# A change to a kernel

A Trainium2 kernel in raw Bass. Each change is traced through the code before it is run; then its result is given, and at the end why.

## The reference

~~~python
import numpy as np
import jax
import jax.numpy as jnp
def _softmax(x, axis=-1):
    return jax.nn.softmax(x, axis=axis)
def _gelu(x):
    return jax.nn.gelu(x, approximate=True)
def _silu(x):
    return jax.nn.silu(x)
def _sigmoid(x):
    return jax.nn.sigmoid(x)
def _layernorm(x, axis=-1, eps=1e-05):
    m = jnp.mean(x, axis=axis, keepdims=True)
    v = jnp.var(x, axis=axis, keepdims=True)
    return (x - m) / jnp.sqrt(v + eps)
def _scatter_add(tgt, idx, src, axis=0):
    return tgt.at[idx].add(src)
def _segment_sum(src, seg, n):
    return jax.ops.segment_sum(src, seg, n)
kernel_name = 'mk_macaron_d1_jaxref_r8_966a44'
def setup_inputs(seed: int=0):
    np.random.seed(seed)
    _w = jnp.asarray
    def _L0_attn_setup():
        import jax, jax.numpy as jnp
        import numpy as np
        HIDDEN = 256
        KEY_DIM = 256
        NUM_HEADS = 16
        EPS = 1e-05
        def rms_norm(x, w, eps=EPS):
            ms = jnp.mean(x * x, axis=-1, keepdims=True)
            return x * jax.lax.rsqrt(ms + eps) * w
        key = jax.random.key(seed)
        ks = jax.random.split(key, 6)
        bound = 1.0 / np.sqrt(HIDDEN)
        x = jax.random.normal(ks[0], (2, 256, HIDDEN), dtype=jnp.float32)
        rms_w = jnp.ones((HIDDEN,), dtype=jnp.float32)
        Wq = jax.random.uniform(ks[1], (HIDDEN, KEY_DIM), jnp.float32, -bound, bound)
        Wk = jax.random.uniform(ks[2], (HIDDEN, KEY_DIM), jnp.float32, -bound, bound)
        Wv = jax.random.uniform(ks[3], (HIDDEN, KEY_DIM), jnp.float32, -bound, bound)
        Wo = jax.random.uniform(ks[4], (KEY_DIM, HIDDEN), jnp.float32, -bound, bound)
        return {'x': x, 'rms_w': rms_w, 'Wq': Wq, 'Wk': Wk, 'Wv': Wv, 'Wo': Wo}
    _L0_attn_in = _L0_attn_setup()
    def _L0_ffn_setup():
        import jax, jax.numpy as jnp
        import numpy as np
        B, S, D, FF, E = (4, 256, 256, 1024, 2)
        key = jax.random.key(seed)
        k0, k1, k2, k3, k4 = jax.random.split(key, 5)
        s = 0.02
        return {'hidden_states': jax.random.normal(k0, (B, S, D), jnp.float32), 'gate_w': jax.random.normal(k1, (E, D), jnp.float32) * s, 'w_gate': jax.random.normal(k2, (E, FF, D), jnp.float32) * s, 'w_up': jax.random.normal(k3, (E, FF, D), jnp.float32) * s, 'w_down': jax.random.normal(k4, (E, D, FF), jnp.float32) * s}
    _L0_ffn_in = _L0_ffn_setup()
    _d = {'L0_attn_x': _L0_attn_in['x'], 'L0_attn_rms_w': _L0_attn_in['rms_w'], 'L0_attn_Wq': _L0_attn_in['Wq'], 'L0_attn_Wk': _L0_attn_in['Wk'], 'L0_attn_Wv': _L0_attn_in['Wv'], 'L0_attn_Wo': _L0_attn_in['Wo'], 'L0_ffn_gate_w': _L0_ffn_in['gate_w'], 'L0_ffn_w_gate': _L0_ffn_in['w_gate'], 'L0_ffn_w_up': _L0_ffn_in['w_up'], 'L0_ffn_w_down': _L0_ffn_in['w_down']}
    _x0 = _d['L0_attn_x']
    _d['L0_attn_x'] = jax.random.normal(jax.random.fold_in(jax.random.key(seed), 1), (8, 512, 256), dtype=_x0.dtype)
    del _x0
    return _d
def reference(L0_attn_x, L0_attn_rms_w, L0_attn_Wq, L0_attn_Wk, L0_attn_Wv, L0_attn_Wo, L0_ffn_gate_w, L0_ffn_w_gate, L0_ffn_w_up, L0_ffn_w_down):
    def _L0_attn_ref(x, rms_w, Wq, Wk, Wv, Wo):
        import jax, jax.numpy as jnp
        import numpy as np
        HIDDEN = 256
        KEY_DIM = 256
        NUM_HEADS = 16
        EPS = 1e-05
        def rms_norm(x, w, eps=EPS):
            ms = jnp.mean(x * x, axis=-1, keepdims=True)
            return x * jax.lax.rsqrt(ms + eps) * w
        B, S, _ = x.shape
        residual = x
        xn = rms_norm(x, rms_w)
        q = (xn @ Wq).reshape(B, S, NUM_HEADS, KEY_DIM // NUM_HEADS)
        k = (xn @ Wk).reshape(B, S, NUM_HEADS, KEY_DIM // NUM_HEADS)
        v = (xn @ Wv).reshape(B, S, NUM_HEADS, KEY_DIM // NUM_HEADS)
        scale = 1.0 / jnp.sqrt(jnp.float32(KEY_DIM))
        scores = jnp.einsum('bshd,bthd->bhst', q, k) * scale
        causal = jnp.tril(jnp.ones((S, S), dtype=bool))
        scores = jnp.where(causal[None, None], scores, -jnp.inf)
        probs = jax.nn.softmax(scores, axis=-1)
        out = jnp.einsum('bhst,bthd->bshd', probs, v).reshape(B, S, KEY_DIM)
        return out @ Wo + residual
    def _L0_ffn_ref(hidden_states, gate_w, w_gate, w_up, w_down):
        import jax, jax.numpy as jnp
        import numpy as np
        B, S, D, FF, E = (4, 256, 256, 1024, 2)
        b, s, d = hidden_states.shape
        x = hidden_states.reshape(-1, d)
        logits = x @ gate_w.T
        probs = jax.nn.softmax(logits.astype(jnp.float32), axis=-1)
        sel = jnp.argmax(probs, axis=-1)
        top_w = jnp.take_along_axis(probs, sel[:, None], axis=-1)
        onehot = jax.nn.one_hot(sel, gate_w.shape[0], dtype=x.dtype)
        g = jnp.einsum('td,efd->etf', x, w_gate)
        u = jnp.einsum('td,efd->etf', x, w_up)
        h = jax.nn.silu(g) * u
        y = jnp.einsum('etf,edf->etd', h, w_down)
        out = jnp.einsum('etd,te->td', y, onehot * top_w)
        return out.reshape(b, s, d)
    x = L0_attn_x
    x = x + 0.5 * _L0_ffn_ref(_layernorm(x, axis=-1), L0_ffn_gate_w, L0_ffn_w_gate, L0_ffn_w_up, L0_ffn_w_down)
    x = x + _L0_attn_ref(_layernorm(x, axis=-1), L0_attn_rms_w, L0_attn_Wq, L0_attn_Wk, L0_attn_Wv, L0_attn_Wo)
    x = x + 0.5 * _L0_ffn_ref(_layernorm(x, axis=-1), L0_ffn_gate_w, L0_ffn_w_gate, L0_ffn_w_up, L0_ffn_w_down)
    return x
_drawn_inputs = setup_inputs
def setup_inputs(seed=0):
    import zlib
    import numpy as np
    out = dict(_drawn_inputs(seed))
    spreads = {'L0_attn_rms_w': (1.0, 0.6)}
    factors = {'L0_attn_Wq': 8.0,
     'L0_attn_Wk': 8.0,
     'L0_attn_Wv': 2.836,
     'L0_attn_Wo': 2.777,
     'L0_ffn_gate_w': 5.196,
     'L0_ffn_w_gate': 3.817,
     'L0_ffn_w_up': 3.774,
     'L0_ffn_w_down': 3.773}
    for name, (base, spread) in spreads.items():
        noise = np.random.default_rng([zlib.crc32(name.encode()), seed]).standard_normal(out[name].shape)
        drawn = base * np.exp(spread * noise) if base else spread * noise
        out[name] = jnp.asarray(drawn.astype(out[name].dtype))
    for name, factor in factors.items():
        out[name] = (out[name] * factor).astype(out[name].dtype)
    return out
~~~

## The kernel

This version passes the check below. Parts that the changes do not touch are left out, as marked.

~~~python
from contextlib import ExitStack
import concourse.bass as bass
from concourse import mybir
F32 = mybir.dt.float32
F32R = mybir.dt.float32r
BF16 = mybir.dt.bfloat16
F16 = mybir.dt.float16
I32 = mybir.dt.int32
ALU = mybir.AluOpType
ACT = mybir.ActivationFunctionType
AX = mybir.AxisListType
P = 128
B, S, D = 8, 512, 256
E, FF = 2, 1024
H = 16
HD = D // H
T = S // P
KB = D // P
FB = FF // P
EPS = 1e-5
HUGE = 3e38
QPART = [0, 1, 0, 1]
KPART = [0, 0, 1, 1]
ROWS = HD * len(QPART)
MAX_ROWS = 3
MAX_AT_ROW = ROWS + 1
VW = 2 * HD + 1
HALVES = 2
HH = H // HALVES
GROUPS = 4
HG = H // GROUPS
PAIRS = HG // 2
ATTN_EXP = 5
MAX_SCALE = 2.0**15
TWO_SCALES = 2.0**113 * (1 + 0x7800 / 2**23)
WQ, WK, WV, WO = 0, D, 2 * D, 3 * D
QF = FB // 2
WE = 2 * 2 * KB * FF
DE = 2 * FB * D
XSCALE = 2.0**11
H_SCALE = 2.0**-54
PASSES = [[("first", 0)], [("first", 1)], [("first", 2), ("first", 3)], [("first", 4), ("first", 5)], [("second", 0)],
          [("second", 1)], [("first", 6)], [("first", 7), ("second", 2)], [("second", 3), ("second", 4)],
          [("second", 5)], [("second", 6)], [("second", 7)]]
ITEMS = [(n, i, what, b) for n, batches in enumerate(PASSES) for i, (what, b) in enumerate(batches)]
ITEM_OF = {(what, b): k for k, (n, i, what, b) in enumerate(ITEMS)}
SLOTS = [T * len(batches) + 1 for batches in PASSES]
ITEM_AT, SLOT_AT = [0], [0]
# ... lines 49 to 51 left out
UNITS = [(n, s, q) for n, slots in enumerate(SLOTS) for s in range(slots) for q in range(2)]
MAX_SLOTS = max(SLOTS)
PLACES = MAX_SLOTS * P
MAX_COUNT = 2**10
XBUFS = 6
ROUTES = 4
ONES_UNIT = 8
SPARE = [u for u, (n, s, q) in enumerate(UNITS) if q == 1 and n in (0, 1, len(PASSES) - 1)]
LAST_EARLY = max(u for u in SPARE if UNITS[u][0] < 2)
FIRST_LATE = min(u for u in SPARE if UNITS[u][0] >= 2)
S_FILLS = [[(0, 3, 0)], [(1, 3, 0)], [(0, 0, 0), (0, 2, 128)], [(1, 0, 0), (1, 2, 128)], [(0, 1, 0), (1, 1, 256)]]
ST_FILLS = [[(0, 0, 0)], [(1, 0, 0)], [(0, 1, 0), (0, 3, 384)], [(1, 1, 0), (1, 3, 384)], [(0, 2, 0), (1, 2, 256)]]
KINDS = len(S_FILLS)
FILLS = KINDS * PAIRS
PARTS = B * GROUPS
PROJ = [("q", 0), ("k", 0), ("v", 0), ("v", 1), ("q", 1), ("k", 1)]
NP = len(PROJ)
GU_PIECES, DOWN_PIECES = 8, 4
PIECES = GU_PIECES + DOWN_PIECES + KB
UNIT_POINTS = 6
SLOT_POINTS = 2 * UNIT_POINTS
PASS_AT = [SLOT_POINTS * at for at in SLOT_AT[:4]] + [336, 396, 462, 522, 630, 738, 798, 865]
PART_AT = 115
PART_POINTS = 21
FILL_POINTS = PART_POINTS / 10
LEAD = 33
PAIR_LAG = 9
NORM_AT = [-40, -39.5, -38.5, -36, -34, -32.4]
RESIDUAL_AT = -33
PROJ_AT = [-30.7, -28.2, -25.7, -23.2, -20.7, -18.2]
STORE_LAG = 1.0
QK_IN_AT = [-22, -16, -14, -14]
MAX_PARTS_AT = 21.5
ROW_MAX_AT = 24
SOFTMAX_AT = 31
PV_LAG = 3
ROW_MIN_LAG = 0.0
HID_LAG = 0.0
TANH_LAG = 0.0
EXP_LAG = 0.0
GATHER_LAG = 8
UPDATE_LAG = 16
OUT_AT = [122, 123.5, 125.5, 127.5]
ROUTE_STEPS = [("l_stats", 0, 0.0), ("l_stats", 1, 0.5), ("l_rstd", 0, 1.5), ("l_norm", 0, 4.0),
               ("l_split", 0, 6.0), ("l_dlogit", 0, 6.5), ("l_exp", 0, 10.5), ("l_prefix", 0, 11.0),
               ("l_pos", 0, 11.2), ("l_coef", 0, 13.0), ("l_scatter", 0, 14.5), ("l_load", 0, 19.0)]
START_AT = {("l_stats", 0): -60, ("l_stats", 1): -59.9, ("l_rstd", 0): -59.8, ("l_norm", 0): -59.7,
            ("l_split", 0): -59.6, ("l_dlogit", 0): -56.5, ("l_exp", 0): -56.4, ("l_prefix", 0): -55.9,
            ("l_pos", 0): -55.8, ("l_coef", 0): 20, ("l_scatter", 0): -55, ("l_load", 0): -54}
MAX_AT = [-59, -58, -57, -56, -55, -54, -53, -52, -51.2, -51, -46.8, -46.6]
SCALE_AT = [-50.5, 3.9, 23]
SPLIT_AT = [-50, -49, -48, -47, -46, 1.2, 2.2, 4, 5, 7, 13, 15, 26, 28]
def part_at(p, point):
    return PART_AT + PART_POINTS * p + point
def master():
    plan = []
    def put(at, *stage):
        plan.append((at, len(plan), stage))
    for u, (n, s, q) in enumerate(UNITS):
        p = PASS_AT[n] + SLOT_POINTS * s + UNIT_POINTS * q
        if s == 0 and q == 1:
            put(p, "flags", n)
        for kb in range(KB):
            put(p + kb, "gate", u, kb)
            put(p + 2 + kb, "up", u, kb)
            put(p + 10 + kb, "down", u, kb)
# ... lines 118 to 123 left out
    for k, (n, i, what, b) in enumerate(ITEMS):
        end = PASS_AT[n] + SLOT_POINTS * SLOTS[n] + 5.2 * i
        put(end + GATHER_LAG, "y_gather", k)
        at = end + UPDATE_LAG
        if what == "first":
            at = min(at, part_at(GROUPS * b, NORM_AT[0]) - 1)
        put(at, "x_update", k)
        at = PASS_AT[n] - LEAD - PAIR_LAG * (len(PASSES[n]) - 1 - i)
        if what == "second":
            at = max(at, part_at(GROUPS * b, OUT_AT[3] + 1))
        elif b >= 2:
            put(at - 8, "x_load", b)
        for stage, part, off in ROUTE_STEPS:
# ... lines 137 to 141 left out
    for w, at in enumerate(MAX_AT):
        put(at, "w_max", w)
    for k, at in enumerate(SCALE_AT):
# ... lines 145 to 149 left out
        first = GROUPS * b
# ... lines 151 to 177 left out
    def __init__(self, eng, sem):
        self.eng, self.sem, self.n = eng, sem, 0
    def __call__(self, ins):
        self.n += 1
        ins.then_inc(self.sem, 1)
        self.eng.wait_ge(self.sem, self.n)
def macaron(nc, x, rms_w, gate_w, w_gate, w_up, w_down, w_attn, out):
    with ExitStack() as ctx:
        def sb(name, shape, dt):
            return ctx.enter_context(nc.sbuf_tensor(name, shape, dt))
        def bank(name):
            return ctx.enter_context(nc.psum_tensor(name, [P, S], F32))
        def sem(name):
            return ctx.enter_context(nc.semaphore(name))
        def sems(name, n):
            return [sem(f"{name}{i}") for i in range(n)]
        w16 = sb("w16", [P, E * WE], F16)
# ... lines 195 to 197 left out
        x_buf = [sb(f"x_buf{n}", [P, T, D], F32) for n in range(XBUFS)]
        o_buf = sb("o_buf", [P, T, D], F32)
        xn_f = sb("xn_f", [P, T, D], F32)
        xs = sb("xs", [P, T, 2, D], F16)
        x_t = [sb(f"x_t{n}", [P, 2 * KB * PLACES], F16) for n in range(2)]
        ys = [sb(f"ys{n}", [P, D], F32) for n in range(2)]
        yt = [sb(f"yt{n}", [P, T, D], F32) for n in range(2)]
        xt_hi = sb("xt_hi", [P, KB, S], F32R)
        xt_lo = sb("xt_lo", [P, KB, S], F32R)
        hid = sb("hid", [P, 2, S], F32)
# ... lines 208 to 234 left out
        tmp_pool = sb("tmp_pool", [P, 2, T], F32)
        row_min = sb("row_min", [P, 2, HG, T, T], F32)
        max_parts = sb("max_parts", [P, MAX_ROWS, HG * T], F16)
        max_rest = sb("max_rest", [P, HG, T], F32)
        max_rows = sb("max_rows", [MAX_ROWS * HG * T, P], F16)
        o_sum = sb("o_sum", [P, 2, T, HD], F32)
        recip = sb("recip", [P, 2, T], F32)
# ... lines 242 to 249 left out
        e_abs = sb("e_abs", [P, T], F32)
        prob = sb("prob", [P, T], F32)
        sel0 = [sb(f"sel0{n}", [P, T + 1], BF16) for n in range(2)]
        from_top = [sb(f"from_top{n}", [P, T], F32) for n in range(2)]
        from_top_i = sb("from_top_i", [P, T], I32)
        high_place = sb("high_place", [P, T], F32)
        place = [sb(f"place{n}", [P, T], I32) for n in range(ROUTES)]
        coef = [sb(f"coef{n}", [P, T], F32) for n in range(ROUTES)]
        low_count = [sb(f"low_count{n}", [1, 1], I32) for n in range(3)]
        w_max = sb("w_max", [P, GU_PIECES + DOWN_PIECES], F32)
        w_max1 = sb("w_max1", [P, 3], F32)
# ... lines 261 to 265 left out
        w_two16 = sb("w_two16", [1, 2], BF16)
        w_scale = sb("w_scale", [P, 3, 2], F32)
        g_scale = sb("g_scale", [P, 1], F32)
        y_scale = sb("y_scale", [P, 1], F32)
        s_scale = sb("s_scale", [P, 1], F32)
        ps_g, ps_u, ps_y = bank("ps_g"), bank("ps_u"), bank("ps_y")
        ps_w = [bank(f"ps_w{n}") for n in range(3)]
        ps_v = [bank(f"ps_v{n}") for n in range(2)]
        ps_o = [v[:, 0:2 * T * VW].rearrange("p (h i c) -> p h i c", h=2, i=T) for v in ps_v]
        qk_scratch = nc.dram_tensor("qk_scratch", [2 * HALVES, 2, HH, HD, S], F16, kind="Internal").ap()
        max_scratch = nc.dram_tensor("max_scratch", [GROUPS, MAX_ROWS * HG * T, P], F16, kind="Internal").ap()
        x_sorted = [nc.dram_tensor(f"x_sorted{n}", [PLACES, 2 * D], F16, kind="Internal").ap() for n in range(2)]
        y_sorted = [nc.dram_tensor(f"y_sorted{n}", [PLACES, D], F32, kind="Internal").ap() for n in range(2)]
        w_in = sems("w_in", PIECES)
        small_in, x_in, x_out = sem("small_in"), sems("x_in", B), sems("x_out", B)
        max_saved, max_in = sem("max_saved"), sem("max_in")
        qk_saved, qk_loaded = sems("qk_saved", HALVES), sems("qk_loaded", GROUPS)
        zeroed, scattered, xt_loaded = sems("zeroed", 2), sem("scattered"), sem("xt_loaded")
        y_saved, gathered = sems("y_saved", 2), sems("gathered", 2)
        const_ready, ones_ready, diff_ready = sem("const_ready"), sem("ones_ready"), sem("diff_ready")
        zero_ready, v_ones_ready = sem("zero_ready"), sem("v_ones_ready")
# ... lines 287 to 291 left out
        l_dlogit, l_exp, l_prefix, l_pos = sem("l_dlogit"), sem("l_exp"), sem("l_prefix"), sem("l_pos")
# ... lines 293 to 295 left out
        g_done, u_done, tanh_done = sem("g_done"), sem("u_done"), sem("tanh_done")
        gated, h_done = sem("gated"), sem("h_done")
        h_hi_done, h_lo_done = sem("h_hi_done"), sem("h_lo_done")
        down_done, y_copied, x_updated = sem("down_done"), sem("y_copied"), sem("x_updated")
        proj_done, part1_done, part2_done = sem("proj_done"), sem("part1_done"), sem("part2_done")
        min_done = sem("min_done")
        s_done, max_done, max_parts_done, mt_done, max_rows_done = (
# ... lines 303 to 307 left out
        dve_link, pool_link = sem("dve_link"), sem("pool_link")
        def flat(ap):
            return ap.rearrange("p a b -> p (a b)")
        def w_at(kind, part, kb, f):
            return ((kind * 2 + part) * KB + kb) * FF + f
        def wd_at(part, f):
            return (part * FB + f) * D
# ... lines 315 to 336 left out
        def x_of(b):
            return x_buf[b % XBUFS]
        sets = {st[1:3]: n for n, st in enumerate([st for st in order if st[0] == "transpose" and st[3] == 0])}
        bank_of, free, turns = {}, {}, [None, None, None]
        for st in order:
# ... lines 342 to 352 left out
        def lo_of(f):
            if f % KINDS == KINDS - 1:
                return lo_pool_done, f // KINDS + 1
            return lo_done, f - f // KINDS + 1
        def y_stores(n, parity):
            return 16 * ((SLOT_AT[n + 1] + 1 - parity) // 2)
        def gate_bank(u):
            return ps_v[0] if u in SPARE else ps_g
        def up_bank(u):
            return ps_v[1] if u in SPARE else ps_u
        def bank_user(u):
            same = [v for v in range(max(u - 2, 0), u) if (v in SPARE) == (u in SPARE)]
            return same[-1] if same else None
        def x_t_of(n):
            return x_t[n % 2][:, 0:2 * KB * P * SLOTS[n]].rearrange("p (c t) -> p c t", c=2 * KB)
        block = ctx.enter_context(nc.Block())
        @block.sync
        def _(sp):
            def batch_view(ap, b):
                return ap[b].rearrange("(i p) d -> p i d", p=P)
            sp.dma_start(x_of(0)[:], batch_view(x, 0)).then_inc(x_in[0], 16)
            sp.dma_start(o_buf[:, 0:E, :], gate_w.partition_broadcast(P)).then_inc(small_in, 16)
            sp.dma_start(rms_col[:], rms_w).then_inc(small_in, 16)
            def zero(n, blocks):
                for i in blocks:
                    sp.dma_start(x_sorted[n][i * P:(i + 1) * P, :], yt[0][:, 0, :].bitcast(F16)).then_inc(zeroed[n], 16)
            for w in range(PIECES):
                sp.dma_start(stage[w], raw[w]).then_inc(w_in[w], 16)
                if w == GU_PIECES // 2 - 1:
                    sp.wait_ge(zero_ready, 1)
                    zero(0, range(SLOTS[0]))
                elif w == GU_PIECES + DOWN_PIECES - 1:
                    sp.dma_start(x_of(1)[:], batch_view(x, 1)).then_inc(x_in[1], 16)
            for st in order:
                what = st[0]
                if what == "x_load":
                    b = st[1]
                    if b >= XBUFS:
                        sp.wait_ge(x_out[b - XBUFS], 16)
                    elif b >= 3:
                        sp.wait_ge(w_ready, PIECES)
                    sp.dma_start(x_of(b)[:], batch_view(x, b)).then_inc(x_in[b], 16)
                elif what == "l_load":
                    n = st[1]
                    sp.wait_ge(scattered, 64 * ITEM_AT[n + 1])
                    if n >= 2:
                        sp.wait_ge(u_done, 2 * SLOT_AT[n - 1])
                    sp.dma_start_transpose(x_t_of(n), x_sorted[n % 2][0:P * SLOTS[n], :]).then_inc(xt_loaded, 16)
                    if n == 0:
                        zero(1, range(MAX_SLOTS))
                        zero(0, range(SLOTS[0], MAX_SLOTS))
                elif what == "x_update" and ITEMS[st[1]][2] == "second":
                    k = st[1]
                    b = ITEMS[k][3]
                    sp.wait_ge(x_updated, k + 1)
                    sp.dma_start(batch_view(out, b), x_of(b)[:]).then_inc(x_out[b], 16)
                elif what == "qk_store" and PROJ[st[2]][0] != "v":
                    b, m = st[1:]
                    kind, g = PROJ[m]
                    c = "qk".index(kind)
                    sp.wait_ge(part2_done, NP * b + m + 1)
                    sp.dma_start(qk_scratch[2 * g + c].rearrange("r h d t -> (h d) r t"),
                                 qk_parts[:, c]).then_inc(qk_saved[g], 16)
                elif what == "qk_in":
                    p = st[1]
                    b, r = p // GROUPS, p % GROUPS
                    g = r * HALVES // GROUPS
                    sp.wait_ge(qk_saved[g], 32 * (b + 1))
                    if b == 0:
                        sp.wait_ge(ones_ready, 1)
                    else:
                        sp.wait_ge(st_done, FILLS * (p - GROUPS + 1))
                    to = slice(HG * r, HG * r + HG)
                    of = slice(HG * r - HH * g, HG * r - HH * g + HG)
# ... lines 427 to 432 left out
                elif what == "row_max":
                    p = st[1]
                    g = p % GROUPS
                    heads = slice(HG * g, HG * g + HG)
                    sp.wait_ge(max_rows_done, p + 1)
                    sp.dma_start(max_scratch[g], max_rows[:]).then_inc(max_saved, 16)
                    sp.wait_ge(max_saved, 16 * (p + 1))
                    sp.dma_start(qt[MAX_AT_ROW:MAX_AT_ROW + MAX_ROWS, heads].rearrange("r h t -> r (h t)"),
                                 max_scratch[g].rearrange("(r n) s -> r (n s)", r=MAX_ROWS)).then_inc(max_in, 16)
            for b in range(B):
                sp.wait_ge(x_out[b], 16)
        @block.gpsimd
        def _(pool):
            link = Links(pool, pool_link)
            pool.memset(yt[0][:, 0, :], 0.0).then_inc(zero_ready, 1)
            link(pool.memset(ident[:], 0.0))
            link(pool.affine_select(out=ident[:], in_=ident[:], compare_op=ALU.not_equal, fill=1.0,
                                    base=0, pattern=[[-1, P]], channel_multiplier=1))
# ... lines 451 to 467 left out
            for st in order:
# ... lines 469 to 476 left out
                    link(pool.tensor_scalar(l_minus_mean[:], mean, -1.0, None, ALU.mult))
                    link(pool.tensor_tensor(l_scale[:], l_tmp[:], minus_half[:], ALU.pow))
                    pool.tensor_tensor(l_shift[:], l_scale[:], l_minus_mean[:], ALU.mult).then_inc(l_rstd, 1)
                elif what == "l_split":
                    n = st[1]
                    pool.wait_ge(l_hi, n + 1)
                    pool.tensor_tensor(xs[:, :, 1, :], xn_f[:], xs[:, :, 0, :], ALU.subtract).then_inc(l_lo, 1)
                elif what == "l_scatter":
                    n = st[1]
                    pool.wait_ge(l_pos, n + 1)
                    pool.wait_ge(l_lo, n + 1)
                    p = ITEMS[n][0]
                    if p == 0:
                        pool.wait_ge(zeroed[0], 16 * SLOTS[0])
                    elif p < 3:
                        pool.wait_ge(zeroed[p % 2], 16 * MAX_SLOTS)
                    if p >= 2:
                        pool.wait_ge(xt_loaded, 16 * (p - 1))
                    for i in range(T):
                        pool.indirect_dma_start(
                            x_sorted[p % 2], bass.IndirectOffsetOnAxis(ap=place[n % ROUTES][:, i:i + 1], axis=0),
                            xs[:, i].rearrange("p a d -> p (a d)"), None).then_inc(scattered, 16)
                elif what == "y_gather":
                    n = st[1]
                    p = ITEMS[n][0]
                    for parity in range(2):
                        pool.wait_ge(y_saved[parity], y_stores(p, parity))
                    if n >= 2:
                        pool.wait_ge(x_updated, n - 1)
                    elif n == 0:
                        for parity in range(2):
                            pool.wait_ge(zeroed[parity], 16 * MAX_SLOTS)
                    for i in range(T):
                        pool.indirect_dma_start(
                            yt[n % 2][:, i, :], None, y_sorted[p % 2][0:P * SLOTS[p], :],
                            bass.IndirectOffsetOnAxis(ap=place[n % ROUTES][:, i:i + 1], axis=0)
                        ).then_inc(gathered[n % 2], 16)
                elif what == "rstd":
                    b = st[1]
# ... lines 516 to 524 left out
                    pool.tensor_scalar(res_scale[:], scales[:, 0], 1.0, None,
                                       ALU.add).then_inc(res_scale_done, 1)
                elif what == "ones":
                    pool.wait_ge(w_ready, GU_PIECES)
# ... lines 529 to 544 left out
        def _(act):
            for st in order:
# ... lines 547 to 587 left out
                elif what == "tanh":
# ... lines 589 to 593 left out
                    if u >= 2:
                        act.wait_ge(h_lo_done, 2 * u - 2)
                    act.activation(hid[:, u % 2, :], gate_bank(u)[:], ACT.Tanh, scale=g_scale[:]).then_inc(tanh_done, 1)
                elif what == "h_split":
                    u = st[1]
                    act.wait_ge(h_done, u + 1)
                    if u >= 2:
                        act.wait_ge(down_done, u - 1)
                    act.activation(h_hi[:, u % 2], hid[:, u % 2, :], ACT.Copy).then_inc(h_hi_done, 1)
                elif what == "y_out":
                    g = st[1]
                    act.wait_ge(down_done, 2 * g + 2)
                    if g >= 2:
                        act.wait_ge(y_saved[g % 2], 16 * (g // 2))
                    act.activation(ys[g % 2][:], ps_y[:, 0:D], ACT.Copy).then_inc(y_copied, 1)
                elif what == "y_store":
                    g = st[1]
                    n, s, _ = UNITS[2 * g]
                    act.wait_ge(y_copied, g + 1)
                    if s == 0 and n >= 2:
                        for parity in range(min(ITEM_AT[n - 1], 2)):
                            act.wait_ge(gathered[parity], 64 * ((ITEM_AT[n - 1] + 1 - parity) // 2))
                    act.dma_start(y_sorted[n % 2][s * P:(s + 1) * P, :], ys[g % 2][:]).then_inc(y_saved[g % 2], 16)
                elif what == "norm":
                    b = st[1]
# ... lines 619 to 673 left out
        def _(dve):
# ... lines 675 to 678 left out
            for st in order:
# ... lines 680 to 687 left out
                elif what == "w_scale":
# ... lines 689 to 713 left out
                    ins = dve.tensor_copy(w_scale[:, k], ps[:, 0:2])
                    if k == 0:
                        link(ins)
                        dve.tensor_scalar(y_scale[:], w_scale[:, 0, 0:1], w_scale[:, 0, 0:1], H_SCALE * 2.0**24,
                                          ALU.mult, ALU.mult)
                        ins = dve.tensor_scalar(g_scale[:], w_scale[:, 0, 1:2], 0.5 / XSCALE, None, ALU.mult)
                        ins.then_inc(w_scale_done, 1)
                    else:
                        ins.then_inc(w_scale_done, 1)
                        dve.wait_ge(w_scale_done, k + 1)
                        if k == 1:
                            link(dve.tensor_scalar(y_scale[:], y_scale[:], w_scale[:, 1, 0:1], None, ALU.mult))
                        else:
                            dve.tensor_scalar(s_scale[:], w_scale[:, 2, 1:2], w_scale[:, 2, 1:2], -1.0 / 16.0,
                                              ALU.mult, ALU.mult).then_inc(s_scale_done, 1)
# ... lines 729 to 759 left out
                elif what == "l_dlogit":
# ... lines 761 to 774 left out
                    dve.scalar_tensor_tensor(out=neg_abs[:], in0=dlogit[:], scalar=-1.0, in1=dlogit[:],
                                             op0=ALU.mult, op1=ALU.min).then_inc(l_dlogit, 1)
                elif what == "l_pos":
                    n = st[1]
                    ps = bank_of["l_prefix", n, 0]
                    r = n % ROUTES
                    dve.wait_ge(l_dlogit, n + 1)
                    dve.wait_ge(l_prefix, n + 1)
                    if n >= ROUTES:
                        dve.wait_ge(gathered[n % 2], 64 * ((n - ROUTES) // 2 + 1))
                    p, i = ITEMS[n][0:2]
                    ins = dve.tensor_tensor(place[r][:], high_place[:], ps[:, 0:T], ALU.add)
                    if i == len(PASSES[p]) - 1:
                        ins = dve.tensor_copy(low_count[p % 3][:], ps[0:1, T:T + 1])
                    ins.then_inc(l_pos, 1)
                elif what == "l_coef":
                    n = st[1]
                    r = n % ROUTES
                    dve.wait_ge(l_exp, n + 1)
                    link(dve.tensor_scalar(prob[:], e_abs[:], 1.0, y_scale[:], ALU.add, ALU.mult))
                    link(dve.reciprocal(coef[r][:], prob[:]))
                elif what == "x_update":
                    n = st[1]
                    b = ITEMS[n][3]
                    dve.wait_ge(gathered[n % 2], 64 * (n // 2 + 1))
                    for i in range(T):
                        ins = dve.scalar_tensor_tensor(out=x_of(b)[:, i, :], in0=yt[n % 2][:, i, :],
                                                       scalar=coef[n % ROUTES][:, i:i + 1], in1=x_of(b)[:, i, :],
                                                       op0=ALU.mult, op1=ALU.add)
                    ins.then_inc(x_updated, 1)
                elif what == "hid":
                    u = st[1]
                    h = hid[:, u % 2, :]
# ... lines 808 to 814 left out
                elif what == "stats":
                    b, part = st[1:]
                    if part == 0:
                        dve.wait_ge(x_updated, ITEM_OF["first", b] + 1)
                    for i in halves[part]:
                        ins = dve.bn_stats(bn6[:, i, :], x_of(b)[:, i, :])
                    if part:
# ... lines 822 to 858 left out
                elif what == "row_min":
# ... lines 860 to 873 left out
                    if f == FILLS - 1:
                        dve.wait_ge(max_done, FILLS * p + f)
                        dve.tensor_reduce(row_min[:, p % 2, :, 0, 2], row_min[:, p % 2, :, 1:, 0], AX.X,
                                          ALU.min).then_inc(min_done, 1)
                elif what == "max_parts":
                    p = st[1]
                    dve.wait_ge(max_done, FILLS * (p + 1))
                    dve.wait_ge(min_done, p + 1)
                    if p:
                        dve.wait_ge(mt_done, p)
                    minima = row_min[:, p % 2, :, 0, :]
                    part = [max_parts[:, r].rearrange("p (h i) -> p h i", i=T) for r in range(3)]
                    link(dve.tensor_scalar(part[0], minima, -1.0 / MAX_SCALE, None, ALU.mult))
                    link(dve.scalar_tensor_tensor(out=max_rest[:], in0=minima, scalar=-1.0 / MAX_SCALE, in1=part[0],
                                                  op0=ALU.mult, op1=ALU.subtract))
                    link(dve.tensor_copy(part[1], max_rest[:]))
                    dve.tensor_tensor(part[2], max_rest[:], part[1],
                                      ALU.subtract).then_inc(max_parts_done, 1)
                elif what == "p_lo" and st[2] % KINDS < KINDS - 1:
                    f = FILLS * st[1] + st[2]
                    dve.wait_ge(exp_done, f + 1)
                    dve.tensor_tensor(p_lo[:, f % 4], p_f32[:, f % 3], p_hi[:, f % 4],
                                      ALU.subtract).then_inc(lo_done, 1)
                elif what == "o_norm":
                    p, r = st[1:]
# ... lines 899 to 919 left out
            def three(out_ap, a, b, first, last, check=True):
                n = len(a)
                for i in range(n):
                    (a_hi, a_lo), (b_hi, b_lo) = a[i], b[i]
                    for j, (l, r) in enumerate(((a_hi, b_hi), (a_hi, b_lo), (a_lo, b_hi))):
                        ins = pe.matmul(out_ap, l, r, start=first and i == 0 and j == 0,
                                        stop=last and i == n - 1 and j == 2, skip_group_check=not check)
                return ins
            count, expert = {}, {}
            def gate_up(u, kind, part, kb, f):
                n, s, _ = UNITS[u]
                at = w_at(kind, part, kb, f * P)
                if s in (0, SLOTS[n] - 1):
                    at += WE * (s > 0)
                    return w16[:, at:at + P]
                return w16[:, bass.ds(expert[n, s] + at, P)]
            def down(u, part, f):
                n, s, _ = UNITS[u]
                at = wd_at(part, f)
                if s in (0, SLOTS[n] - 1):
                    at += DE * (s > 0)
                    return wd16[:, at:at + D]
                return wd16[:, bass.ds(expert[n, s] // 2 + at, D)]
# ... lines 943 to 1110 left out
def kernel(L0_attn_x, L0_attn_rms_w, L0_attn_Wq, L0_attn_Wk, L0_attn_Wv, L0_attn_Wo, L0_ffn_gate_w,
# ... lines 1112 to 1115 left out
    def rows(w):
        w = np.asarray(w)
        w = w.reshape(*w.shape[:-2], w.shape[-2] // P, P, w.shape[-1])
        return np.ascontiguousarray(np.moveaxis(w, -2, 0))
# ... lines 1120 to 1130 left out
    args = [nc.dram_tensor(n, a.shape, mybir.dt.from_np(a.dtype), kind="ExternalInput").ap()
            for n, a in arrays.items()]
    args.append(nc.dram_tensor("out", (B, S, D), F32, kind="ExternalOutput").ap())
# ... lines 1134 to 1137 left out
~~~

## The check

Each version is built for the chip and then run in the instruction-level simulator with its race detector on. The run must end, and the outputs must be finite and agree with the reference within bounds. A version can fail by a data race, a semaphore race, a deadlock, NaN or inf, wrong values, a read of memory that it has not written, or a refusal by the build. The simulator fills memory that was never written with NaN and refuses most reads of bytes that still belong to an earlier tile.

## Change 1, to the kernel above

~~~diff
--- before.py
+++ after.py
@@ -22,7 +22,7 @@
 QPART = [0, 1, 0, 1]
 KPART = [0, 0, 1, 1]
 ROWS = HD * len(QPART)
-MAX_ROWS = 3
+MAX_ROWS = 2
 MAX_AT_ROW = ROWS + 1
 VW = 2 * HD + 1
 HALVES = 2
@@ -38,6 +38,7 @@
 WE = 2 * 2 * KB * FF
 DE = 2 * FB * D
 XSCALE = 2.0**11
+XW = 2 * D + 32
 H_SCALE = 2.0**-54
 PASSES = [[("first", 0)], [("first", 1)], [("first", 2), ("first", 3)], [("first", 4), ("first", 5)], [("second", 0)],
           [("second", 1)], [("first", 6)], [("first", 7), ("second", 2)], [("second", 3), ("second", 4)],
@@ -89,15 +90,16 @@
 HID_LAG = 0.0
 TANH_LAG = 0.0
 EXP_LAG = 0.0
+COEF_LAG = 1.0
 GATHER_LAG = 8
 UPDATE_LAG = 16
 OUT_AT = [122, 123.5, 125.5, 127.5]
 ROUTE_STEPS = [("l_stats", 0, 0.0), ("l_stats", 1, 0.5), ("l_rstd", 0, 1.5), ("l_norm", 0, 4.0),
-               ("l_split", 0, 6.0), ("l_dlogit", 0, 6.5), ("l_exp", 0, 10.5), ("l_prefix", 0, 11.0),
+               ("l_split", 0, 6.0), ("l_dlogit", 0, 6.0), ("l_low", 0, 8.5), ("l_exp", 0, 10.5), ("l_prefix", 0, 11.0),
                ("l_pos", 0, 11.2), ("l_coef", 0, 13.0), ("l_scatter", 0, 14.5), ("l_load", 0, 19.0)]
 START_AT = {("l_stats", 0): -60, ("l_stats", 1): -59.9, ("l_rstd", 0): -59.8, ("l_norm", 0): -59.7,
-            ("l_split", 0): -59.6, ("l_dlogit", 0): -56.5, ("l_exp", 0): -56.4, ("l_prefix", 0): -55.9,
-            ("l_pos", 0): -55.8, ("l_coef", 0): 20, ("l_scatter", 0): -55, ("l_load", 0): -54}
+            ("l_split", 0): -59.6, ("l_dlogit", 0): -57.5, ("l_low", 0): -56.5, ("l_exp", 0): -56.4, ("l_prefix", 0): -55.9,
+            ("l_pos", 0): -55.8, ("l_coef", 0): -55.7, ("l_scatter", 0): -55, ("l_load", 0): -54}
 MAX_AT = [-59, -58, -57, -56, -55, -54, -53, -52, -51.2, -51, -46.8, -46.6]
 SCALE_AT = [-50.5, 3.9, 23]
 SPLIT_AT = [-50, -49, -48, -47, -46, 1.2, 2.2, 4, 5, 7, 13, 15, 26, 28]
@@ -111,6 +113,7 @@
         p = PASS_AT[n] + SLOT_POINTS * s + UNIT_POINTS * q
         if s == 0 and q == 1:
             put(p, "flags", n)
+            put(p + COEF_LAG, "coef", n)
         for kb in range(KB):
             put(p + kb, "gate", u, kb)
             put(p + 2 + kb, "up", u, kb)
@@ -124,10 +127,7 @@
     for k, (n, i, what, b) in enumerate(ITEMS):
         end = PASS_AT[n] + SLOT_POINTS * SLOTS[n] + 5.2 * i
         put(end + GATHER_LAG, "y_gather", k)
-        at = end + UPDATE_LAG
-        if what == "first":
-            at = min(at, part_at(GROUPS * b, NORM_AT[0]) - 1)
-        put(at, "x_update", k)
+        put(end + UPDATE_LAG, "x_update", k)
         at = PASS_AT[n] - LEAD - PAIR_LAG * (len(PASSES[n]) - 1 - i)
         if what == "second":
             at = max(at, part_at(GROUPS * b, OUT_AT[3] + 1))
@@ -198,10 +198,12 @@
         x_buf = [sb(f"x_buf{n}", [P, T, D], F32) for n in range(XBUFS)]
         o_buf = sb("o_buf", [P, T, D], F32)
         xn_f = sb("xn_f", [P, T, D], F32)
-        xs = sb("xs", [P, T, 2, D], F16)
+        xs_rows = sb("xs_rows", [P, T, XW], F16)
+        xs = xs_rows[:, :, 0:2 * D].rearrange("p i (a d) -> p i a d", a=2)
+        xs_coef = xs_rows[:, :, 2 * D:2 * D + 2].bitcast(F32)
         x_t = [sb(f"x_t{n}", [P, 2 * KB * PLACES], F16) for n in range(2)]
         ys = [sb(f"ys{n}", [P, D], F32) for n in range(2)]
-        yt = [sb(f"yt{n}", [P, T, D], F32) for n in range(2)]
+        zeros = sb("zeros", [P, XW], F16)
         xt_hi = sb("xt_hi", [P, KB, S], F32R)
         xt_lo = sb("xt_lo", [P, KB, S], F32R)
         hid = sb("hid", [P, 2, S], F32)
@@ -235,7 +237,6 @@
         tmp_pool = sb("tmp_pool", [P, 2, T], F32)
         row_min = sb("row_min", [P, 2, HG, T, T], F32)
         max_parts = sb("max_parts", [P, MAX_ROWS, HG * T], F16)
-        max_rest = sb("max_rest", [P, HG, T], F32)
         max_rows = sb("max_rows", [MAX_ROWS * HG * T, P], F16)
         o_sum = sb("o_sum", [P, 2, T, HD], F32)
         recip = sb("recip", [P, 2, T], F32)
@@ -254,7 +255,8 @@
         from_top_i = sb("from_top_i", [P, T], I32)
         high_place = sb("high_place", [P, T], F32)
         place = [sb(f"place{n}", [P, T], I32) for n in range(ROUTES)]
-        coef = [sb(f"coef{n}", [P, T], F32) for n in range(ROUTES)]
+        coef_in = [sb(f"coef_in{n}", [P, MAX_SLOTS], F32) for n in range(2)]
+        coef = [sb(f"coef{n}", [P, MAX_SLOTS], F32) for n in range(2)]
         low_count = [sb(f"low_count{n}", [1, 1], I32) for n in range(3)]
         w_max = sb("w_max", [P, GU_PIECES + DOWN_PIECES], F32)
         w_max1 = sb("w_max1", [P, 3], F32)
@@ -266,7 +268,7 @@
         w_two16 = sb("w_two16", [1, 2], BF16)
         w_scale = sb("w_scale", [P, 3, 2], F32)
         g_scale = sb("g_scale", [P, 1], F32)
-        y_scale = sb("y_scale", [P, 1], F32)
+        y_inv = sb("y_inv", [P, 1], F32)
         s_scale = sb("s_scale", [P, 1], F32)
         ps_g, ps_u, ps_y = bank("ps_g"), bank("ps_u"), bank("ps_y")
         ps_w = [bank(f"ps_w{n}") for n in range(3)]
@@ -274,7 +276,7 @@
         ps_o = [v[:, 0:2 * T * VW].rearrange("p (h i c) -> p h i c", h=2, i=T) for v in ps_v]
         qk_scratch = nc.dram_tensor("qk_scratch", [2 * HALVES, 2, HH, HD, S], F16, kind="Internal").ap()
         max_scratch = nc.dram_tensor("max_scratch", [GROUPS, MAX_ROWS * HG * T, P], F16, kind="Internal").ap()
-        x_sorted = [nc.dram_tensor(f"x_sorted{n}", [PLACES, 2 * D], F16, kind="Internal").ap() for n in range(2)]
+        x_sorted = [nc.dram_tensor(f"x_sorted{n}", [PLACES, XW], F16, kind="Internal").ap() for n in range(2)]
         y_sorted = [nc.dram_tensor(f"y_sorted{n}", [PLACES, D], F32, kind="Internal").ap() for n in range(2)]
         w_in = sems("w_in", PIECES)
         small_in, x_in, x_out = sem("small_in"), sems("x_in", B), sems("x_out", B)
@@ -296,7 +298,8 @@
         g_done, u_done, tanh_done = sem("g_done"), sem("u_done"), sem("tanh_done")
         gated, h_done = sem("gated"), sem("h_done")
         h_hi_done, h_lo_done = sem("h_hi_done"), sem("h_lo_done")
-        down_done, y_copied, x_updated = sem("down_done"), sem("y_copied"), sem("x_updated")
+        down_done, y_copied = sem("down_done"), sem("y_copied")
+        l_coef, coef_loaded, coef_done, y_inv_done = sem("l_coef"), sems("coef_loaded", 2), sem("coef_done"), sem("y_inv_done")
         proj_done, part1_done, part2_done = sem("proj_done"), sem("part1_done"), sem("part2_done")
         min_done = sem("min_done")
         s_done, max_done, max_parts_done, mt_done, max_rows_done = (
@@ -375,7 +378,7 @@
             sp.dma_start(rms_col[:], rms_w).then_inc(small_in, 16)
             def zero(n, blocks):
                 for i in blocks:
-                    sp.dma_start(x_sorted[n][i * P:(i + 1) * P, :], yt[0][:, 0, :].bitcast(F16)).then_inc(zeroed[n], 16)
+                    sp.dma_start(x_sorted[n][i * P:(i + 1) * P, :], zeros[:]).then_inc(zeroed[n], 16)
             for w in range(PIECES):
                 sp.dma_start(stage[w], raw[w]).then_inc(w_in[w], 16)
                 if w == GU_PIECES // 2 - 1:
@@ -397,14 +400,19 @@
                     sp.wait_ge(scattered, 64 * ITEM_AT[n + 1])
                     if n >= 2:
                         sp.wait_ge(u_done, 2 * SLOT_AT[n - 1])
-                    sp.dma_start_transpose(x_t_of(n), x_sorted[n % 2][0:P * SLOTS[n], :]).then_inc(xt_loaded, 16)
+                    sp.dma_start_transpose(x_t_of(n), x_sorted[n % 2][0:P * SLOTS[n], 0:2 * D]).then_inc(xt_loaded, 16)
+                    if n >= 2:
+                        sp.wait_ge(coef_done, n - 1)
+                    sp.dma_start(coef_in[n % 2][:, 0:SLOTS[n]].unsqueeze(2), x_sorted[n % 2][
+                        0:P * SLOTS[n], 2 * D:2 * D + 2].bitcast(F32).rearrange("(s p) c -> p s c", p=P),
+                        allow_slow_non_contiguous=True).then_inc(coef_loaded[n % 2], 16)
                     if n == 0:
                         zero(1, range(MAX_SLOTS))
                         zero(0, range(SLOTS[0], MAX_SLOTS))
                 elif what == "x_update" and ITEMS[st[1]][2] == "second":
                     k = st[1]
                     b = ITEMS[k][3]
-                    sp.wait_ge(x_updated, k + 1)
+                    sp.wait_ge(gathered[k % 2], 64 * (k // 2 + 1))
                     sp.dma_start(batch_view(out, b), x_of(b)[:]).then_inc(x_out[b], 16)
                 elif what == "qk_store" and PROJ[st[2]][0] != "v":
                     b, m = st[1:]
@@ -444,7 +452,8 @@
         @block.gpsimd
         def _(pool):
             link = Links(pool, pool_link)
-            pool.memset(yt[0][:, 0, :], 0.0).then_inc(zero_ready, 1)
+            pool.memset(zeros[:], 0.0).then_inc(zero_ready, 1)
+            pool.memset(xs_rows[:, :, 2 * D:], 0.0)
             link(pool.memset(ident[:], 0.0))
             link(pool.affine_select(out=ident[:], in_=ident[:], compare_op=ALU.not_equal, fill=1.0,
                                     base=0, pattern=[[-1, P]], channel_multiplier=1))
@@ -477,7 +486,7 @@
                     link(pool.tensor_scalar(l_minus_mean[:], mean, -1.0, None, ALU.mult))
                     link(pool.tensor_tensor(l_scale[:], l_tmp[:], minus_half[:], ALU.pow))
                     pool.tensor_tensor(l_shift[:], l_scale[:], l_minus_mean[:], ALU.mult).then_inc(l_rstd, 1)
-                elif what == "l_split":
+                elif what == "l_low":
                     n = st[1]
                     pool.wait_ge(l_hi, n + 1)
                     pool.tensor_tensor(xs[:, :, 1, :], xn_f[:], xs[:, :, 0, :], ALU.subtract).then_inc(l_lo, 1)
@@ -485,6 +494,7 @@
                     n = st[1]
                     pool.wait_ge(l_pos, n + 1)
                     pool.wait_ge(l_lo, n + 1)
+                    pool.wait_ge(l_coef, n + 1)
                     p = ITEMS[n][0]
                     if p == 0:
                         pool.wait_ge(zeroed[0], 16 * SLOTS[0])
@@ -495,21 +505,28 @@
                     for i in range(T):
                         pool.indirect_dma_start(
                             x_sorted[p % 2], bass.IndirectOffsetOnAxis(ap=place[n % ROUTES][:, i:i + 1], axis=0),
-                            xs[:, i].rearrange("p a d -> p (a d)"), None).then_inc(scattered, 16)
+                            xs_rows[:, i, :], None).then_inc(scattered, 16)
+                elif what == "coef":
+                    n = st[1]
+                    pool.wait_ge(coef_loaded[n % 2], 16 * (n // 2 + 1))
+                    if n == 0:
+                        pool.wait_ge(y_inv_done, 1)
+                    elif n >= 2:
+                        pool.wait_ge(y_copied, SLOT_AT[n - 1])
+                    pool.tensor_scalar(coef[n % 2][:, 0:SLOTS[n]], coef_in[n % 2][:, 0:SLOTS[n]], y_inv[:], None,
+                                       ALU.mult).then_inc(coef_done, 1)
                 elif what == "y_gather":
                     n = st[1]
                     p = ITEMS[n][0]
                     for parity in range(2):
                         pool.wait_ge(y_saved[parity], y_stores(p, parity))
                     if n >= 2:
-                        pool.wait_ge(x_updated, n - 1)
-                    elif n == 0:
-                        for parity in range(2):
-                            pool.wait_ge(zeroed[parity], 16 * MAX_SLOTS)
+                        pool.wait_ge(gathered[n % 2], 64 * (n // 2))
+                    b = ITEMS[n][3]
                     for i in range(T):
                         pool.indirect_dma_start(
-                            yt[n % 2][:, i, :], None, y_sorted[p % 2][0:P * SLOTS[p], :],
-                            bass.IndirectOffsetOnAxis(ap=place[n % ROUTES][:, i:i + 1], axis=0)
+                            x_of(b)[:, i, :], None, y_sorted[p % 2][0:P * SLOTS[p], :],
+                            bass.IndirectOffsetOnAxis(ap=place[n % ROUTES][:, i:i + 1], axis=0), compute_op=ALU.add
                         ).then_inc(gathered[n % 2], 16)
                 elif what == "rstd":
                     b = st[1]
@@ -605,7 +622,9 @@
                     act.wait_ge(down_done, 2 * g + 2)
                     if g >= 2:
                         act.wait_ge(y_saved[g % 2], 16 * (g // 2))
-                    act.activation(ys[g % 2][:], ps_y[:, 0:D], ACT.Copy).then_inc(y_copied, 1)
+                    n, s, _ = UNITS[2 * g]
+                    act.wait_ge(coef_done, n + 1)
+                    act.activation(ys[g % 2][:], ps_y[:, 0:D], ACT.Copy, scale=coef[n % 2][:, s:s + 1]).then_inc(y_copied, 1)
                 elif what == "y_store":
                     g = st[1]
                     n, s, _ = UNITS[2 * g]
@@ -714,7 +733,7 @@
                     ins = dve.tensor_copy(w_scale[:, k], ps[:, 0:2])
                     if k == 0:
                         link(ins)
-                        dve.tensor_scalar(y_scale[:], w_scale[:, 0, 0:1], w_scale[:, 0, 0:1], H_SCALE * 2.0**24,
+                        dve.tensor_scalar(y_inv[:], w_scale[:, 0, 1:2], w_scale[:, 0, 1:2], 1.0 / (H_SCALE * 2.0**24),
                                           ALU.mult, ALU.mult)
                         ins = dve.tensor_scalar(g_scale[:], w_scale[:, 0, 1:2], 0.5 / XSCALE, None, ALU.mult)
                         ins.then_inc(w_scale_done, 1)
@@ -722,7 +741,7 @@
                         ins.then_inc(w_scale_done, 1)
                         dve.wait_ge(w_scale_done, k + 1)
                         if k == 1:
-                            link(dve.tensor_scalar(y_scale[:], y_scale[:], w_scale[:, 1, 0:1], None, ALU.mult))
+                            dve.tensor_scalar(y_inv[:], y_inv[:], w_scale[:, 1, 1:2], None, ALU.mult).then_inc(y_inv_done, 1)
                         else:
                             dve.tensor_scalar(s_scale[:], w_scale[:, 2, 1:2], w_scale[:, 2, 1:2], -1.0 / 16.0,
                                               ALU.mult, ALU.mult).then_inc(s_scale_done, 1)
@@ -789,19 +808,11 @@
                     ins.then_inc(l_pos, 1)
                 elif what == "l_coef":
                     n = st[1]
-                    r = n % ROUTES
                     dve.wait_ge(l_exp, n + 1)
-                    link(dve.tensor_scalar(prob[:], e_abs[:], 1.0, y_scale[:], ALU.add, ALU.mult))
-                    link(dve.reciprocal(coef[r][:], prob[:]))
-                elif what == "x_update":
-                    n = st[1]
-                    b = ITEMS[n][3]
-                    dve.wait_ge(gathered[n % 2], 64 * (n // 2 + 1))
-                    for i in range(T):
-                        ins = dve.scalar_tensor_tensor(out=x_of(b)[:, i, :], in0=yt[n % 2][:, i, :],
-                                                       scalar=coef[n % ROUTES][:, i:i + 1], in1=x_of(b)[:, i, :],
-                                                       op0=ALU.mult, op1=ALU.add)
-                    ins.then_inc(x_updated, 1)
+                    if n:
+                        dve.wait_ge(scattered, 64 * n)
+                    link(dve.tensor_scalar(prob[:], e_abs[:], 1.0, None, ALU.add))
+                    dve.reciprocal(xs_coef, prob[:].unsqueeze(2)).then_inc(l_coef, 1)
                 elif what == "hid":
                     u = st[1]
                     h = hid[:, u % 2, :]
@@ -815,7 +826,8 @@
                 elif what == "stats":
                     b, part = st[1:]
                     if part == 0:
-                        dve.wait_ge(x_updated, ITEM_OF["first", b] + 1)
+                        k = ITEM_OF["first", b]
+                        dve.wait_ge(gathered[k % 2], 64 * (k // 2 + 1))
                     for i in halves[part]:
                         ins = dve.bn_stats(bn6[:, i, :], x_of(b)[:, i, :])
                     if part:
@@ -882,13 +894,10 @@
                     if p:
                         dve.wait_ge(mt_done, p)
                     minima = row_min[:, p % 2, :, 0, :]
-                    part = [max_parts[:, r].rearrange("p (h i) -> p h i", i=T) for r in range(3)]
+                    part = [max_parts[:, r].rearrange("p (h i) -> p h i", i=T) for r in range(MAX_ROWS)]
                     link(dve.tensor_scalar(part[0], minima, -1.0 / MAX_SCALE, None, ALU.mult))
-                    link(dve.scalar_tensor_tensor(out=max_rest[:], in0=minima, scalar=-1.0 / MAX_SCALE, in1=part[0],
-                                                  op0=ALU.mult, op1=ALU.subtract))
-                    link(dve.tensor_copy(part[1], max_rest[:]))
-                    dve.tensor_tensor(part[2], max_rest[:], part[1],
-                                      ALU.subtract).then_inc(max_parts_done, 1)
+                    dve.scalar_tensor_tensor(out=part[1], in0=minima, scalar=-1.0 / MAX_SCALE, in1=part[0],
+                                             op0=ALU.mult, op1=ALU.subtract).then_inc(max_parts_done, 1)
                 elif what == "p_lo" and st[2] % KINDS < KINDS - 1:
                     f = FILLS * st[1] + st[2]
                     dve.wait_ge(exp_done, f + 1)
~~~

### Trace

1. Hunks in order.
- `MAX_ROWS` 3 to 2: `max_parts`, `max_rows`, `max_scratch`, rows of `qt`.
- `XW = 544`, `COEF_LAG`.
- `ROUTE_STEPS`, `START_AT`: new `l_low` at 8.5, `l_dlogit` earlier, first `l_coef` at -55.7.
- `master`: new stage `coef`; the `min` clamp on `x_update` goes.
- SBUF: `xs_rows` with views `xs`, `xs_coef`; `zeros` replaces `yt`; `max_rest` goes; `coef_in`, `coef` [P, 9] twice; `y_inv`.
- `x_sorted` rows widen to 544; semaphores `l_coef`, `coef_loaded`, `coef_done`, `y_inv_done` come, `x_updated` goes.
- SP: zero fill from `zeros`, load of `coef_in`, output store waits on `gathered`.
- Pool: two memsets, `l_low`, scatter of whole rows, `coef`, gather with `compute_op=ALU.add` into `x_of(b)`.
- ACT: `y_out` scales by `coef`.
- DVE: `y_inv`, `l_coef` writes `xs_coef`, `x_update` removed, `stats` waits on `gathered`, two-part maximum.

2. `y_inv` on DVE. At k == 0, after `link(ins)`, `dve.tensor_scalar(y_inv[:], ...)` carries no increment of its own. The next instruction, the `g_scale` one, does `then_inc(w_scale_done, 1)`. At k == 1 the copy increments again and `dve.wait_ge(w_scale_done, k + 1)` waits for 2 before `y_inv` is read and rewritten. The Trainium skill, page "PSUM — Partial Sum Buffer", says the VectorE queue is strict FIFO, so count 2 lies behind the first write. Pool's `coef` reads `y_inv` after `pool.wait_ge(y_inv_done, 1)` at n == 0. Column 1 of `w_scale` is taken as the inverse of column 0: `g_scale` and `s_scale` use it to undo a scale, and its producer is left out. The old factor was 1/((1+e)·y_scale); the new one is 1/(1+e) times `y_inv`, the same product.

3. Does the startup order deadlock? `SLOTS` = 5, 5, 9, 9, 5, 5, 5, 9, 9, 5, 5, 5, so `SLOT_AT` = 0, 5, 10, 19; `ITEM_AT` = 0, 1, 2, 4, 6. `coef` 0 stands at 0 + 6 + 1 = 7 on Pool; `y_inv_done` comes from `w_scale` k == 1 at 3.9. `l_coef` 0 at -55.7 needs only `l_exp` (-56.4) and precedes `l_scatter` at -55. It no longer reads a weight scale. `y_out` of slot 0 needs `down_done` 2, from `down` at points 16 and 17, later than 7. All these waits point backwards.

4. `xs_rows`, columns 512 to 543. `pool.memset(xs_rows[:, :, 2 * D:], 0.0)` has no increment; the next Pool instruction is `link(pool.memset(ident[:], 0.0))`, after which Pool waits. DVE first writes `xs_coef` after `l_exp` 1, which derives from `l_rstd`, incremented by Pool later. That chain runs through `l_norm` and `l_dlogit`, whose waits are left out. The scatter is issued by Pool after the link and after `pool.wait_ge(l_coef, n + 1)`. For n ≥ 1, `dve.wait_ge(scattered, 64 * n)` keeps the write behind item n-1's four DMAs; scatter n cannot add to the count, since it waits on this `l_coef`. `xs_coef` starts at byte 1024 of 1088-byte rows, 4-byte aligned.

5. `x_sorted` column read. `l_load` n now reads `x_sorted[n % 2]` twice: the transpose (`xt_loaded`) and the `coef_in` load (`coef_loaded`). Pass n+2's scatter overwrites those rows and waits only `xt_loaded >= 16 * (p - 1)`. Is the second read ordered? Pool itself runs `coef` n with `pool.wait_ge(coef_loaded[n % 2], 16 * (n // 2 + 1))`. Positions: `coef` 0 at 7, first scatter of pass 2 at 120-33-9+14.5 = 92.5; `coef` 1 at 67, pass 3 at 228-42+14.5 = 200.5; `coef` 5 at 403, pass 7 at 522-42+14.5 = 494.5; `coef` 9 at 745, pass 11 at 865-33+14.5 = 846.5. The wait comes first each time. The fills after load 0 touch `x_sorted[1]` and rows 640 upward of `x_sorted[0]`, outside the rows read. Unfilled rows give coefficient 0 or a stale finite one, and are never gathered.

6. `coef_in` and `coef`. SP waits `coef_done >= n - 1` before refilling `coef_in[n % 2]`, which is `coef` n-2 finished. Pool waits `y_copied >= SLOT_AT[n - 1]` before rewriting `coef[n % 2]`: for n = 2 that is 5, all of pass 0. ACT waits `coef_done >= n + 1`. The load moves 128 × 9 elements of 4 bytes at most. A Copy with a per-partition `scale` fits the Trainium skill, page "ScalarE: Activation LUTs", which allows [128,1] pointer operands. Partition p of slot s is row s·128+p in both `coef_in` and `ys`.

7. `gathered` counts. Each item adds 64 to its parity; `pool.wait_ge(gathered[n % 2], 64 * (n // 2))` holds item n until n-2 landed, so waits at multiples of 64 are exact. The dropped `zeroed` waits guarded `yt[0]`; `zeros` is never rewritten. `place` reuse keeps its `gathered` wait in `l_pos`.

8. The accumulating gather now writes `x_of(b)` from the DMA engines. The Trainium skill, page "DMA: Bandwidth & Descriptors", allows accumulation from GpSimd and warns that any access beside it must be ordered. Earlier accessors for a "first" item: `x_load`, `l_stats` and `l_norm` of that item. Chain: `l_norm`, `l_hi`, `l_lo`, scatter, `xt_loaded`, matmuls, `y_copied`, `y_saved`, and `pool.wait_ge(y_saved[parity], y_stores(p, parity))`. For a "second" item the attention update of x precedes its `l_stats`, so the same chain covers it. Later readers: `stats` and the output store both wait `64 * (k // 2 + 1)`. For k = 15 that is 512 on parity 1, the eighth item there. `norm` and the residual follow `stats` through lines left out. Buffer reuse for b = 6, 7 waits `x_out`.

9. The clamp guarded `x_update` against `stats`. Does `y_gather` precede `stats` at 115 + 84b - 40, and Pool's `rstd` 1.5 later? b=0: 68 against 75. b=1: 128, 159. b=2: 236, 243. b=3: 241.2, 327. b=4: 344, 411. b=5: 349.2, 495. b=6: 462+60+8 = 530, 579. b=7: 522+108+8 = 638, 663. Every gather is issued first. `x_update` now acts only on SP, for "second" items, 8 points after the gather.

10. Removed DVE blocks. The `link` on the old reciprocal and the `x_update` wait go. `prob` is rewritten at n+1 after `scattered >= 64(n+1)`, which lies behind `l_coef` n+1. `e_abs` is read under `link`. `l_low` moved to 8.5: `xn_f` is next overwritten by `l_norm`, with waits left out; paired items are 9 points apart, so item n+1's `l_norm` falls at 13, after 8.5. Its `l_split` at 15 follows scatter n at 14.5.

11. Two-part maximum. `part[0]` is fp16, `part[1]` the fp16 remainder, about 22 bits together. The same shift is subtracted from a whole row, so it cancels in the normalisation unless it overflows the probabilities. `max_rows` becomes 32 partitions. The contraction height and the read of the old third row of `qt` lie in lines left out. `link` orders the read of `part[0]`. SBUF shrinks: `yt` frees 8192 bytes, additions are 1088 + 256 + 144.

12. No fault follows from the printed lines. The riskiest new access is the accumulating gather into `x_of(b)`, closed by the `y_saved` wait before it and the `gathered` waits after it; next is the `coef_in` read of `x_sorted`, closed by Pool's `coef_loaded` wait. Residual risk is a builder refusal of the new operands, or the unincremented memset. The forecast is a pass.

Verdict before the run: it passes the check (chance of passing: 66 in 100).

### Result

The version produced NaN or inf.

~~~text
NonfiniteError: xs_rows has 5 nan elements, 0.007180606617647059%
~~~

## Trying a fix

The message counts 5 NaN elements in `xs_rows`, 0.00718%, so the checked operand has 69632 = 128 × 544 elements. That is `xs_rows[:, i, :]`, the source of one `l_scatter` DMA. The reciprocal writes `xs_coef` as F32 into columns 512 and 513, but the scatter reads those four bytes as two F16 numbers. The low half is 16 mantissa bits; about one pattern in 32 has an F16 exponent of all ones. Over 128 partitions that gives about four, matching 5. The coefficient is finite; the change's mixed row type sets it off. A repair can carry the rows in a type in which both contents are finite. As F32, a pair of finite F16 values cannot have an all-ones exponent, and the coefficient is itself. Declaring `x_sorted` F32 keeps the indirect destination plain; only the transpose needs an F16 view.

~~~diff
--- before.py
+++ after.py
@@ -204,5 +204,5 @@
         x_t = [sb(f"x_t{n}", [P, 2 * KB * PLACES], F16) for n in range(2)]
         ys = [sb(f"ys{n}", [P, D], F32) for n in range(2)]
-        zeros = sb("zeros", [P, XW], F16)
+        zeros = sb("zeros", [P, XW // 2], F32)
         xt_hi = sb("xt_hi", [P, KB, S], F32R)
         xt_lo = sb("xt_lo", [P, KB, S], F32R)
@@ -277,5 +277,5 @@
         qk_scratch = nc.dram_tensor("qk_scratch", [2 * HALVES, 2, HH, HD, S], F16, kind="Internal").ap()
         max_scratch = nc.dram_tensor("max_scratch", [GROUPS, MAX_ROWS * HG * T, P], F16, kind="Internal").ap()
-        x_sorted = [nc.dram_tensor(f"x_sorted{n}", [PLACES, XW], F16, kind="Internal").ap() for n in range(2)]
+        x_sorted = [nc.dram_tensor(f"x_sorted{n}", [PLACES, XW // 2], F32, kind="Internal").ap() for n in range(2)]
         y_sorted = [nc.dram_tensor(f"y_sorted{n}", [PLACES, D], F32, kind="Internal").ap() for n in range(2)]
         w_in = sems("w_in", PIECES)
@@ -401,9 +401,9 @@
                     if n >= 2:
                         sp.wait_ge(u_done, 2 * SLOT_AT[n - 1])
-                    sp.dma_start_transpose(x_t_of(n), x_sorted[n % 2][0:P * SLOTS[n], 0:2 * D]).then_inc(xt_loaded, 16)
+                    sp.dma_start_transpose(x_t_of(n), x_sorted[n % 2][0:P * SLOTS[n], 0:D].bitcast(F16)).then_inc(xt_loaded, 16)
                     if n >= 2:
                         sp.wait_ge(coef_done, n - 1)
                     sp.dma_start(coef_in[n % 2][:, 0:SLOTS[n]].unsqueeze(2), x_sorted[n % 2][
-                        0:P * SLOTS[n], 2 * D:2 * D + 2].bitcast(F32).rearrange("(s p) c -> p s c", p=P),
+                        0:P * SLOTS[n], D:D + 1].rearrange("(s p) c -> p s c", p=P),
                         allow_slow_non_contiguous=True).then_inc(coef_loaded[n % 2], 16)
                     if n == 0:
@@ -506,5 +506,5 @@
                         pool.indirect_dma_start(
                             x_sorted[p % 2], bass.IndirectOffsetOnAxis(ap=place[n % ROUTES][:, i:i + 1], axis=0),
-                            xs_rows[:, i, :], None).then_inc(scattered, 16)
+                            xs_rows[:, i, :].bitcast(F32), None).then_inc(scattered, 16)
                 elif what == "coef":
                     n = st[1]
~~~

The scatter now reads 272 F32 elements per row, all finite, with the finite check still applied. Row size stays 1088 bytes, so addresses, memory totals and semaphore counts do not move; the transpose still reads the first 512 F16 values and the load the same coefficient bytes. New risk is an F16 view of a DRAM source in the transpose. The larger one is a later fault hidden so far, in the accumulating gather or the scaled copy. Chance of passing: 77 in 100.

The patched version passed the check.

The run confirms that the F32 declarations and views remove the message and that no second fault shows in the simulator; the version was not run on a chip. The patch only quiets the check: row size, copied bytes, waits and arithmetic are as before. It gives up neither an overlap nor a part of the change. The F32 types of `zeros` and `x_sorted` and the transpose's F16 view were tested only together, so none is proven alone.

## Why change 1 failed

The rule comes from the message and the passing run: the simulator tests the elements a DMA reads for finiteness at the operand's dtype, even where the DMA only copies them. Before the change the scatter took its source from `xs`, whose bytes all held true fp16 values, and the coefficients stayed in `coef`, an F32 tensor that the scatter did not read.

Only the checker is shown to object. The Trainium skill, page "DMA: Bandwidth & Descriptors", describes the default DMA copy as a memcpy, with a cast where dtypes differ, and both sides were `F16`.

The trace in hindsight. Step 4 visited the place and closed it on ordering and alignment: "`xs_coef` starts at byte 1024 of 1088-byte rows, 4-byte aligned." It assumed that bytes written in the right order at a legal address are acceptable to every reader, and it never compared the dtype of the write with the dtype of the read.

Three printed lines showed the mismatch: `sb("xs_rows", [P, T, XW], F16)`, `xs_rows[:, :, 2 * D:2 * D + 2].bitcast(F32)`, and the scatter source `xs_rows[:, i, :]`, which covers the coefficient columns without a bitcast. With 512 coefficients in the first item, a NaN pattern in some low half was to be expected. Step 5 spoke of finite coefficients only in the fp32 view.

Step 12 was therefore false in saying "No fault follows from the printed lines". Its list of risks leaves out the scatter's read of `xs_rows`. The patched version keeps the order that steps 4 and 5 traced and changes only the dtype in which the rows are carried.

To carry over. When bytes are written in one dtype and read in another, as with an fp32 value packed into an fp16 tensor through a bitcast, list every access that covers those bytes with the dtype it uses, DMA copies included. For each floating-point dtype, ask whether the bytes can decode as NaN or inf under the simulator's finiteness check.
